# A change to a kernel

A Trainium2 kernel in Tile for eight cores. Each change is traced through the code before it is run; then its result is given, and at the end why.

## The inputs

From the reference program:

~~~python
kernel_name = 'mk_adj_resnorm_d4_adj_r2_2de0ff'
~~~

The reference program's inputs, by name, type and shape, before any split over the cores:

~~~text
x: bfloat16 [8, 1024, 128]
adj: bfloat16 [1024, 1024]
L0_gnn_W: bfloat16 [128, 128]
L0_gnn_b_lin: bfloat16 [128]
L0_gnn_b: bfloat16 [128]
L1_gnn_W1: bfloat16 [128, 256]
L1_gnn_W2: bfloat16 [256, 512]
L1_gnn_W3: bfloat16 [512, 128]
L2_gnn_W1: bfloat16 [256, 128]
L2_gnn_b1: bfloat16 [256]
L2_gnn_g1: bfloat16 [256]
L2_gnn_be1: bfloat16 [256]
L2_gnn_W2: bfloat16 [128, 256]
L2_gnn_b2: bfloat16 [128]
L2_gnn_g2: bfloat16 [128]
L2_gnn_be2: bfloat16 [128]
L3_gnn_W: bfloat16 [128, 384]
~~~

## The kernel

This version passes the check below. Parts that the changes do not touch are left out, as marked.

~~~python
import numpy as np
import concourse.bass as bass
import concourse.tile as tile
from concourse import mybir
BF = mybir.dt.bfloat16
F = mybir.dt.float32
U32 = mybir.dt.uint32
AF = mybir.ActivationFunctionType
ALU = mybir.AluOpType
AX = mybir.AxisListType
ET = mybir.EngineType
EPS = 1e-5
GROUPS = [list(range(8))]
SAFE = 24414.0 / 2
SHIFT = 25.0
CHUNKS = [(0, 4), (4, 2), (6, 2)]
LO, HI = 4.0e-36, 2.0e37
def input_shard_spec():
    return {"x": (("core_a", "core_b", "hbm"), None, None)}
def kernel(tc, ins, outs):
    with tc.manual_schedule(engines={ET.PE, ET.Activation, ET.DVE, ET.Pool, ET.SP}):
        body(tc, ins, outs)
def body(tc, ins, outs):
    nc = tc.nc
    out = outs[0]
    PE, ACT, DVE, POOL = nc.tensor, nc.scalar, nc.vector, nc.gpsimd
    PSUM = bass.MemoryType.PSUM
    pid = POOL.partition_id()
    def mm(o, l, r, start, stop, skip=False):
        return PE.matmul(o, l, r, start=start, stop=stop, skip_group_check=skip)
    def sl(c, w=512):
        return slice(c * w, c * w + w)
    with tc.tile_pool(name="cst", bufs=1) as cst:
        sbg = tc.tile_pool(name="sb0", bufs=1, side="right")
        sb = sbg.__enter__()
        ACT.preload_act_table_set("natural_log_exp_and_others")
        ident = cst.tile([128, 128], BF, name="ident")
        DVE.memset(ident[:], 1.0)
        POOL.affine_select(out=ident[:], in_=ident[:], compare_op=ALU.is_equal, fill=0.0, base=0,
                           pattern=[[-1, 128]], channel_multiplier=1)
        onesf = cst.tile([128, 1], F, name="onesf")
        DVE.memset(onesf[:], 1.0)
        minus = cst.tile([128, 1], F, name="minus")
        DVE.memset(minus[:], -1.0)
        lbias = cst.tile([128, 1], F, name="lbias")
        DVE.memset(lbias[:], -SHIFT)
        nident = cst.tile([128, 128], BF, name="nident")
        POOL.tensor_scalar(nident[:], ident[:], -2.0 ** 60, 0.0, ALU.mult, ALU.add)
        ones = cst.tile([128, 128], BF, name="ones")
        DVE.memset(ones[:], 1.0)
        epst = cst.tile([128, 1], F, name="epst")
        DVE.memset(epst[:], EPS)
        xn = cst.tile([128, 8, 128], BF, name="xn")
# ... lines 54 to 56 left out
        W0 = cst.tile([128, 128], BF, name="W0")
        nc.scalar.dma_start(out=W0[:], in_=ins["L0_gnn_W"][:, :])
        def col(name, key, k, eng):
            t = cst.tile([128, k], BF, name=name)
            eng.dma_start(out=t[:], in_=ins[key].rearrange("(k p) -> p k", p=128))
            return t
        blin = col("blin", "L0_gnn_b_lin", 1, nc.scalar)
        brow = cst.tile([128, 2, 128], BF, name="brow")
        nc.scalar.dma_start(out=brow[:, 0, :], in_=ins["L0_gnn_b_lin"].rearrange("(o c) -> o c", o=1).broadcast_to([128, 128]))
        nc.scalar.dma_start(out=brow[:, 1, :], in_=ins["L0_gnn_b"].rearrange("(o c) -> o c", o=1).broadcast_to([128, 128]))
        Aall = cst.tile([128, 8, 1024], BF, name="Aall")
        A = [Aall[:, t, :] for t in range(8)]
        ATall = cst.tile([128, 8, 8, 128], BF, name="ATall")
        def atc(a, m, c):
            return a[:, 4 * c:4 * c + 4, m, :]
        def nodes(t):
            t0, nt = next(c for c in CHUNKS if c[0] <= t < c[0] + c[1])
            return slice(128 * t0 + t - t0, 128 * (t0 + nt), nt)
        def inorder(a, c):
            if c == 0:
                return a[:, 0:512].rearrange("d (j p) -> d p j", j=4)
            return a[:, 512:1024].rearrange("d (e j p) -> d e p j", e=2, j=2)
        def q4(p):
            return p.rearrange("p (t q) -> p t q", t=4)
        for t in range(8):
            nc.sync.dma_start_transpose(out=ATall[:, t], in_=ins["adj"][128 * t:128 * t + 128, :])
        for t0, nt in CHUNKS:
# ... lines 84 to 86 left out
        W1 = cst.tile([128, 256], BF, name="W1")
        nc.sync.dma_start(out=W1[:], in_=ins["L1_gnn_W1"][:, :])
        W2 = cst.tile([128, 2, 512], BF, name="W2")
        nc.sync.dma_start(out=W2[:], in_=ins["L1_gnn_W2"].rearrange("(k p) h -> p k h", p=128))
        W3 = cst.tile([128, 4, 128], BF, name="W3")
        nc.sync.dma_start(out=W3[:], in_=ins["L1_gnn_W3"].rearrange("(k p) h -> p k h", p=128))
        B1 = cst.tile([128, 2, 128], BF, name="B1")
        nc.sync.dma_start(out=B1[:], in_=ins["L2_gnn_W1"].rearrange("(k p) h -> p k h", p=128))
        B2 = cst.tile([128, 256], BF, name="B2")
        nc.sync.dma_start(out=B2[:], in_=ins["L2_gnn_W2"][:, :])
        WQ = cst.tile([128, 384], BF, name="WQ")
# ... lines 98 to 102 left out
        x1 = cst.tile([128, 8, 128], BF, name="x1")
        x2 = cst.tile([128, 8, 128], BF, name="x2")
        xs = cst.tile([128, 8, 128], BF, name="xs")
        x3 = cst.tile([128, 8, 128], BF, name="x3")
        qT = cst.tile([128, 1024], BF, name="qT")
        kT = cst.tile([128, 1024], BF, name="kT")
        va = cst.tile([128, 8, 4, 33], BF, name="va")
        DVE.memset(va[:, :, :, 32:33], 1.0)
        ha = cst.tile([128, 8, 129], BF, name="ha")
        DVE.memset(ha[:, :, 128:129], 1.0)
        def w8():
            return sb.tile([128, 1024], BF, name="w8", bufs=16)
        def gather(dst, src, name):
            with tc.collective(replica_groups=GROUPS, shared_outs=[dst], sems=1, stream=name) as cc:
                (recv,) = cc.sems
                cc.remote_dma_broadcast_einops(dst, src, remote_sem=recv, repeat="R p f -> S p R f")
                cc.wait_inc(recv, 16, acquire=[dst])
        class LN:
            def __init__(self, T):
                self.T = T
                self.st = sb.tile([128, T, 6], F, name="ln_st", bufs=3)
                self.mv = sb.tile([128, T, 2], F, name="ln_mv", bufs=6)
                self.rs = sb.tile([128, T], F, name="ln_rs", bufs=3)
                self.nm = None
            def stats(self, t, z):
                DVE.bn_stats(self.st[:, t, :], z)
            def aggr(self):
                for t in range(self.T):
                    DVE.bn_aggr(self.mv[:, t, :], self.st[:, t, :])
            def rstd(self, aggr=True):
                if aggr:
                    self.aggr()
                ACT.activation(self.rs[:], self.mv[:, :, 1], AF.Ln, bias=epst[:])
                ACT.activation(self.rs[:], self.rs[:], AF.Exp, scale=-0.5)
            def act_bias(self):
                self.nm = sb.tile([128, self.T], F, name="ln_nm", bufs=3)
                DVE.scalar_tensor_tensor(self.nm[:], self.mv[:, :, 0], -1.0, self.rs[:], ALU.mult, ALU.mult)
            def apply(self, t, z, res, eng):
                if eng is ACT:
                    ACT.activation(res, z, AF.Identity, bias=self.nm[:, t:t + 1], scale=self.rs[:, t:t + 1])
                else:
                    eng.tensor_scalar(res, z, self.mv[:, t, 0:1], self.rs[:, t:t + 1], ALU.subtract, ALU.mult)
        with tc.tile_pool(name="ps", bufs=1, space=PSUM) as ps:
            count = [0]
            def bk(i, shape=(512,), dt=F):
                count[0] += 1
                return ps.tile([128, *shape], dt, name=f"bk{count[0]}", offset=2048 * i)
            def pair(i):
                return [bk(i)[:], bk(i + 1)[:]]
            def warm(n, i):
                p = bk(i, (128,))
                for _ in range(n):
                    mm(p[:], ones[:], ones[:], True, True)
            warm(19, 7)
            xT = sb.tile([128, 8, 128], BF, name="xT")
            hT = sb.tile([128, 8, 128], BF, name="hT")
# ... lines 159 to 167 left out
            def hx(c):
                p = bk(2 + c)
                mm(p[:], W0[:], xTf[:, sl(c)], True, True)
                if c == 0:
                    DVE.tensor_scalar(hTf[:, sl(c)], p[:], blin[:], None, ALU.add)
                else:
                    ACT.activation(hTf[:, sl(c)], p[:], AF.Identity, bias=blin[:])
            def hnat():
                for c in range(2):
                    p = bk(6 + c)
                    for j in range(4):
                        t = 4 * c + j
                        mm(p[:, sl(j, 128)], xT[:, t, :], W0[:], True, True)
                    ACT.copy(ha[:, 4 * c:4 * c + 4, 0:128], p[:].rearrange("p (t c) -> p t c", c=128))
            bsum = sb.tile([128, 128], F, name="bsum")
            xb = sb.tile([128, 8, 128], F, name="xb")
            u0 = sb.tile([128, 8, 129], F, name="u0")
            dha = sb.tile([128, 8, 129], BF, name="dha")
            z0 = sb.tile([128, 8, 128], F, name="z")
            Mk = sb.tile([128, 8, 8, 128], BF, name="Mk")
            hsq = sb.tile([128, 8, 128], BF, name="hsq")
            dtmp = sb.tile([128, 8, 128], BF, name="dtmp")
            dA = sb.tile([128, 8], F, name="dA")
            fl = sb.tile([128, 8], F, name="fl")
            loff = sb.tile([128, 8], F, name="loff")
            rin = sb.tile([128, 8], F, name="rin")
            def l0_square(c):
                DVE.tensor_tensor(hsq[:, 4 * c:4 * c + 4, :], hT[:, 4 * c:4 * c + 4, :], hT[:, 4 * c:4 * c + 4, :], ALU.mult)
            def l0_limit(t, eng):
                eng.tensor_scalar(Mk[:, t], ATall[:, t], 2.0 ** 127, 0.0, ALU.mult, ALU.add)
            def l0_diag(ts):
                for t in ts:
                    POOL.tensor_tensor(dtmp[:, t, :], ATall[:, t, t, :], ident[:], ALU.mult)
# ... lines 201 to 215 left out
            def l0_first(n):
                t0, nt, mp, m0 = units0[n]
                w = 128 * nt
                S = bk(2 * (n % 2), (mp, w))
                for i in range(mp):
                    m = m0 + i
                    mine = t0 <= m < t0 + nt
                    bank = 512 // w
                    mm(S[:, i, :], hT[:, m, :], hTf[:, 128 * t0:128 * t0 + w], i % bank == 0, not mine, skip=True)
                    if mine:
                        mm(S[:, i, sl(m - t0, 128)], nident[:], ident[:], False, True, skip=True)
                E0[n] = w8()[:].rearrange("p (i w) -> p i w", i=mp)
                ACT.activation(E0[n], S[:], AF.Exp, bias=lbias[:])
            def l0_mask(n):
                t0, nt, mp, m0 = units0[n]
                w = 128 * nt
                P0[n] = w8()[:].rearrange("p (i w) -> p i w", i=mp)
                DVE.tensor_tensor(P0[n].rearrange("p i (t q) -> p i t q", t=nt), E0[n].rearrange("p i (t q) -> p i t q", t=nt),
                                  Mk[:, t0:t0 + nt, m0:m0 + mp, :].rearrange("p t m q -> p m t q"), ALU.min)
            def l0_second(n):
                t0, nt, mp, m0 = units0[n]
                if m0 == 0:
                    O0[t0] = bk(6, (1024,)) if t0 == 0 else bk(4 if t0 == 4 else 5, (258,))
                o = O0[t0]
                for i in range(mp):
                    for j in range(nt):
                        f = 512 * (j // 2) + 129 * (j % 2)
                        mm(o[:, f:f + 129], P0[n][:, i, sl(j, 128)], ha[:, m0 + i, :], m0 + i == 0 and j % 2 == 0, m0 + i == 7, skip=True)
            lns = [LN(4), LN(2), LN(2)]
            def l0_out(t0):
                l = lns[(0, 0, 1, 2)[t0 // 2]]
                nt = l.T
                cs = slice(t0, t0 + nt)
                o = O0[t0]
                for j in range(nt):
                    f = 512 * (j // 2) + 129 * (j % 2)
                    DVE.scalar_tensor_tensor(u0[:, t0 + j, :], o[:, f:f + 129], fl[:, t0 + j:t0 + j + 1], dha[:, t0 + j, :], ALU.mult, ALU.add)
                DVE.reciprocal(rin[:, cs], u0[:, cs, 128])
                yield
                for g in range(nt // 2):
                    DVE.tensor_copy(loff[:, t0 + 2 * g:t0 + 2 * g + 2], o[:, 512 * g + 128:512 * g + 258:129])
                for j in range(nt):
                    t = t0 + j
                    DVE.scalar_tensor_tensor(z0[:, t, :], u0[:, t, 0:128], rin[:, t:t + 1], xb[:, t, :], ALU.mult, ALU.add)
                yield
                for j in range(nt):
                    l.stats(j, z0[:, t0 + j, :])
                l.rstd()
                if t0 == 0:
                    l.act_bias()
                    for j in range(4):
                        l.apply(j, z0[:, j, :], x1[:, j, :], (POOL, ACT)[j % 2])
                else:
                    l.act_bias()
                    l.apply(0, z0[:, t0, :], x1[:, t0, :], DVE)
                    l.apply(1, z0[:, t0 + 1, :], x1[:, t0 + 1, :], ACT)
            def xbias(ts):
                for t in ts:
                    POOL.tensor_tensor(xb[:, t, :], xn[:, t, :], bsum[:], ALU.add)
# ... lines 275 to 283 left out
            l0_square(0)
            l0_first(0)
            l0_first(1)
            l0_diag(range(4))
            xbias(range(4))
            l0_diag(range(4, 8))
            hnat()
# ... lines 291 to 293 left out
            steps = {2: [lambda: l0_limit(4, DVE)],
# ... lines 295 to 297 left out
                     6: [lambda: next(selfs[1])],
                     7: [lambda: next(selfs[1], 0)], }
            todo = []
            for i in range(2, 11):
                if i < 8:
                    l0_first(i)
                for step in steps.get(i, ()):
                    step()
                if i < 9:
                    l0_mask(i - 1)
                if i < 10:
                    l0_second(i - 2)
                for _ in range({6: 1, 7: 1, 8: 3, 9: 3}.get(i, 0) if todo else 0):
                    if todo and next(todo[0], "end") == "end":
                        todo.pop(0)
                if i - 2 in (3, 5, 7):
                    todo.append(l0_out({3: 0, 5: 4, 7: 6}[i - 2]))
            pdeg = bk(3, (8,))
            for t in range(8):
                for m in range(8):
                    mm(pdeg[:, t:t + 1], ATall[:, t, m, :], ones[:, 0:1], t == 0 and m == 0, False, skip=True)
                    mm(pdeg[:, t:t + 1], A[m][:, sl(t, 128)], ones[:, 0:1], False, m == 7, skip=True)
            p2 = pair(6)
            for m in range(4):
                for c in range(2):
                    mm(q4(p2[c]), x1[:, m, :], atc(ATall, m, c), m == 0, False)
            deg = sb.tile([128, 8], F, name="deg")
            for g in todo:
                for _ in g:
                    pass
            DVE.tensor_tensor(deg[:], pdeg[:], dA[:], ALU.subtract)
            junk = sb.tile([128, 1024], BF, name="junk")
            B1T = cst.tile([128, 256], BF, name="B1T")
            B2T = cst.tile([128, 2, 128], BF, name="B2T")
            def contract(p, lhs, rhs, m0=0):
                for m in range(m0, 6):
                    for c in range(2):
                        mm(q4(p[c]), lhs(m), atc(rhs, m, c), m == 0, False)
                for c in range(2):
                    for m in (6, 7):
                        mm(q4(p[c]), lhs(m), atc(rhs, m, c), False, m == 7)
# ... lines 339 to 344 left out
            bd = sb.tile([128, 2, 128], BF, name="bd")
# ... lines 346 to 353 left out
            G = sb.tile([128, 2, 128], BF, name="G")
            DVE.tensor_tensor(G[:], pg[:], bd[:], ALU.mult)
            h1 = sb.tile([128, 8, 256], BF, name="h1")
# ... lines 357 to 372 left out
            GG = sb.tile([128, 2, 128], BF, name="GG")
            ACT.copy(GG[:], pg[:])
            X = sb.tile([128, 128], F, name="X")
            tr = sb.tile([128, 1], F, name="tr")
            trb = sb.tile([128, 3], BF, name="trb")
            pts = sb.tile([128, 3], F, name="pts")
            ok = sb.tile([128, 8], F, name="ok")
            chk = sb.tile([128, 1024], BF, name="chk")
            cnt = sb.tile([128, 1], F, name="cnt")
            cnts = sb.tile([128, 8], F, name="cnts")
            cnt1 = sb.tile([128, 1], F, name="cnt1")
            redoi = sb.tile([128, 1], mybir.dt.int32, name="redoi")
# ... lines 385 to 389 left out
            def flags():
                DVE.reduce_sum(cnt1[:], cnts[:], axis=AX.X)
                DVE.tensor_scalar(ok[:], loff[:], HI, None, ALU.is_le)
                DVE.scalar_tensor_tensor(ok[:], u0[:, :, 128], LO, ok[:], ALU.is_ge, ALU.mult)
                for l, t in zip(lns, (0, 4, 6)):
                    o = ok[:, t:t + l.T]
                    DVE.scalar_tensor_tensor(o, l.mv[:, :, 1], 1.0e30, o, ALU.is_le, ALU.mult)
                DVE.reduce_sum(bad[:], ok[:], axis=AX.X)
                DVE.tensor_scalar(bad[:], bad[:], -1.0, 8.0, ALU.mult, ALU.add)
                DVE.tensor_tensor(trb[:, 1:2], bad[:], cnt1[:], ALU.add)
                DVE.tensor_copy(trb[:, 2:3], cnt1[:])
            good = sb.tile([128, 1], F, name="good")
            bad = sb.tile([128, 1], F, name="bad")
            badi = sb.tile([128, 1], mybir.dt.int32, name="badi")
            WQs = cst.tile([128, 128], BF, name="WQs")
# ... lines 405 to 425 left out
            def w2(q, k):
                for c in range(2):
                    mm(pq[q][c], W2[:, k, sl(q, 128)], g2T[k][:, sl(c)], k == 0, k == 1)
            def relu2(q):
                ACT.activation(h2T[q][:, sl(0)], pq[q][0], AF.Relu)
                DVE.tensor_scalar(h2T[q][:, sl(1)], pq[q][1], 0.0, None, ALU.max)
# ... lines 432 to 456 left out
            s3 = sb.tile([128, 8, 128], BF, name="s3")
            for c in range(2):
                p = bk(c)
                for q in range(4):
                    for j in range(4):
                        mm(p[:, sl(j, 128)], h2T[q][:, sl(4 * c + j, 128)], W3[:, q, :], q == 0 and j == 0, q == 3, skip=True)
                (ACT.copy if c == 0 else DVE.tensor_copy)(s3[:, 4 * c:4 * c + 4, :].rearrange("p t c -> p (t c)"), p[:])
            dinv = cst.tile([128, 8], F, name="dinv")
            ACT.activation(dinv[:], deg[:], AF.Ln, bias=onesf[:])
            ACT.activation(dinv[:], dinv[:], AF.Exp, scale=-0.5)
            dhi = sb.tile([128, 8], BF, name="dhi")
            dlo = sb.tile([128, 8], F, name="dlo")
            DVE.tensor_copy(dhi[:], dinv[:])
            DVE.tensor_tensor(dlo[:], dinv[:], dhi[:], ALU.subtract)
            dd = sb.tile([128, 2, 1024], BF, name="dd")
            for t in range(8):
                POOL.tensor_scalar(dd[:, 0, sl(t, 128)], ident[:], dinv[:, t:t + 1], 0.0, ALU.mult, ALU.add)
                POOL.tensor_scalar(dd[:, 1, sl(t, 128)], ident[:], dlo[:, t:t + 1], 0.0, ALU.mult, ALU.add)
# ... lines 475 to 482 left out
            rd = sb.tile([128, 8], F, name="rd")
            nmd = sb.tile([128, 8], F, name="nmd")
            ls = [LN(4), LN(4)]
            def l1_norm():
                for c in range(2):
                    l = ls[c]
                    cs = slice(4 * c, 4 * c + 4)
                    for j in range(4):
                        l.stats(j, za[4 * c + j])
                    l.rstd()
                    DVE.tensor_tensor(rd[:, cs], l.rs[:], dinv[:, cs], ALU.mult)
                    DVE.scalar_tensor_tensor(nmd[:, cs], l.mv[:, :, 0], -1.0, rd[:, cs], ALU.mult, ALU.mult)
                    for j in range(2):
                        t = 4 * c + j
                        DVE.tensor_scalar(xs[:, t, :], za[t], l.mv[:, j, 0:1], rd[:, t:t + 1], ALU.subtract, ALU.mult)
                        t += 2
                        ACT.activation(xs[:, t, :], za[t], AF.Identity, bias=nmd[:, t:t + 1], scale=rd[:, t:t + 1])
            redo_flag = nc.values_load(redoi[0:1, 0:1], min_val=0, max_val=1)
            l1_norm()
            def redo():
                sq = Mk
                DVE.tensor_tensor(sq[:], ATall[:], ATall[:], ALU.mult)
                qt = sb.tile([128, 128], BF, name="redo_q")
                sm = sb.tile([128, 16], F, name="redo_s")
                zt = sb.tile([128, 128], F, name="redo_z")
                ex, ext = [sb.tile([128, 1024], BF, name=f"redo{i}") for i in range(2)]
                big = sb.tile([128, 1024], F, name="T", bufs=2)
                with tc.For_i(0, 8, 1) as t:
                    ACT.copy(qt[:], hT[:, bass.ds(t, 1), :].rearrange("d o p -> d (o p)"))
                    S = bk(0, (1024,))
                    for c in range(2):
                        mm(S[:, sl(c)], qt[:], hTn[:, sl(c)], True, True)
                    ACT.copy(ext[:], ATall[:, bass.ds(t, 1)].rearrange("p o m q -> p (o m q)"))
                    p = bk(6, (1024,), BF)
                    for m in range(8):
                        PE.transpose(p[:, sl(m, 128)], ext[:, sl(m, 128)], ident[:])
                    ACT.copy(ex[:], p[:])
                    DVE.tensor_tensor(big[:], S[:], ex[:], ALU.mult)
                    DVE.tensor_scalar(junk[:], big[:], 0.0, None, ALU.is_equal)
                    DVE.scalar_tensor_tensor(big[:], junk[:], -1.0e16, big[:], ALU.mult, ALU.add)
                    DVE.reduce_max(sm[:, 0:1], big[:], axis=AX.X)
# ... lines 524 to 543 left out
                for k in range(4):
                    p = bk(k % 2)
# ... lines 546 to 548 left out
                for k in range(2):
                    p = pair(6 * k)
# ... lines 551 to 553 left out
                for q in range(4):
                    p = pair(6 * (q % 2))
# ... lines 556 to 559 left out
                for c in range(2):
                    p = bk(c)
# ... lines 562 to 571 left out
            with tc.If(redo_flag == 1):
                redo()
            def x2_apply(c, engines):
                ls[c].act_bias()
                for j, e in enumerate(engines):
                    ls[c].apply(j, za[4 * c + j], x2[:, 4 * c + j, :], e)
            x2_apply(0, (DVE, DVE, ACT, ACT))
            agc = w8()
            af = sb.tile([128, 1024], F, name="T", bufs=2)
            ref = sb.tile([128, 1], F, name="ref")
            nref = sb.tile([128, 1], F, name="nref")
            rhl = sb.tile([128, 2], BF, name="rhl")
            dB = sb.tile([128, 1024], F, name="T", bufs=2)
            p2 = pair(0)
            for m in range(4):
                for c in range(2):
                    mm(q4(p2[c]), xs[:, m, :], atc(ATall, m, c), m == 0, False, skip=True)
            for h in range(2):
                p = bk(6 + h)
                for s in range(2):
                    mm(p[:], ones[:], dd[:, s, sl(h)], s == 0, s == 1)
                ACT.copy(dB[:, sl(h)], p[:])
            for c in range(2):
                for m in range(4, 8):
                    mm(q4(p2[c]), xs[:, m, :], atc(ATall, m, c), False, False, skip=True)
                for j in range(4):
                    mm(p2[c][:, sl(j, 128)], xs[:, 4 * c + j, :], ident[:], False, j == 3, skip=True)
            DVE.tensor_tensor(ref[:], p2[0][:, 0:1], dB[:, 0:1], ALU.mult)
            for c in range(2):
                DVE.tensor_tensor(af[:, sl(c)], p2[c], dB[:, sl(c)], ALU.mult)
                if c == 0:
                    DVE.tensor_scalar(nref[:], ref[:], -1.0, None, ALU.mult)
                    ACT.activation(agc[:, sl(c)], af[:, sl(c)], AF.Identity, bias=nref[:])
                else:
                    DVE.tensor_scalar(agc[:, sl(c)], af[:, sl(c)], ref[:], None, ALU.subtract)
            DVE.tensor_copy(rhl[:, 0:1], ref[:])
            DVE.tensor_tensor(rhl[:, 1:2], ref[:], rhl[:, 0:1], ALU.subtract)
            x2_apply(1, (ACT, ACT, ACT, ACT))
            hp = [pair(6), pair(2)]
            for c in range(2):
                for k in range(2):
# ... lines 613 to 619 left out
            x2T = w8()
            ACT.copy(x2T[:], pt[:])
            warm(70, 1)
            wr = sb.tile([128, 2], F, name="wr")
            def batch_stats(tiles, K, tag, shift=None):
                st = sb.tile([128, K, 3], F, name=f"bst{tag}")
                DVE.memset(st[:, :, 0:1], 1.0)
                raw = sb.tile([128, K, 2, 6], F, name=f"braw{tag}")
                for c in range(2):
                    for k in range(K):
                        DVE.bn_stats(raw[:, k, c, :], tiles[k][c])
                if shift is not None:
                    DVE.reduce_sum(shift[:], pw[:].rearrange("p (k s) -> p k s", s=2), axis=AX.X)
                for k in range(K):
                    DVE.bn_aggr(st[:, k, 1:3], raw[:, k, :, :].rearrange("p c s -> p (c s)"))
                if shift is not None:
                    DVE.tensor_tensor(st[:, :, 1], st[:, :, 1], shift[:], ALU.add)
                al = sb.tile([128, 8, K * 3], F, name=f"ball{tag}")
                gather(al[:], st[:].rearrange("p k s -> p (k s)"), "bn" + tag)
                mv = sb.tile([128, K, 2], F, name=f"bmv{tag}")
                for k in range(K):
                    DVE.bn_aggr(mv[:, k, :], al[:, :, 3 * k:3 * k + 3])
                rs = sb.tile([128, K], F, name=f"brs{tag}")
                ACT.activation(rs[:], mv[:, :, 1], AF.Ln, bias=epst[:])
                ACT.activation(rs[:], rs[:], AF.Exp, scale=-0.5)
                return mv, rs
            mv, rs = batch_stats(hp, 2, "a", wr)
            sc = sb.tile([128, 2], F, name="sc")
            tb = sb.tile([128, 2], F, name="tb")
# ... lines 649 to 666 left out
            sc2 = sb.tile([128, 1], F, name="sc2")
            tb2 = sb.tile([128, 1], F, name="tb2")
            flag = nc.values_load(badi[0:1, 0:1], min_val=0, max_val=1)
            nm2 = sb.tile([128, 1], F, name="nm2")
# ... lines 671 to 685 left out
            def x3_apply(c, j, eng):
                ls[c].apply(j, za[4 * c + j], x3[:, 4 * c + j, :], eng)
# ... lines 688 to 693 left out
            def turn_x3(c, i):
                p = bk(i, (1024,), BF)
                for j in range(4):
                    PE.transpose(p[:, sl(j, 128)], x3[:, 4 * c + j, :], ident[:])
                o = x3T[:, sl(c)]
                i = p[:, sl(0)]
                if c == 0:
                    DVE.tensor_copy(o.rearrange("d (p j) -> d j p", j=4), i.rearrange("d (j p) -> d j p", j=4))
                else:
                    for e in range(2):
                        DVE.tensor_copy(o[:, sl(e, 256)].rearrange("d (p j) -> d j p", j=2), i[:, sl(e, 256)].rearrange("d (j p) -> d j p", j=2))
            def proj(c, i, w, dst, copy):
                p = bk(i)
                mm(p[:], w[:], x3T[:, sl(c)], True, True)
                copy(dst[:, sl(c)], p[:])
            def proj_v(c, i):
                p = bk(i)
                for j in range(4):
                    t = 4 * c + j
                    mm(p[:, sl(j, 128)], x3T[:, sl(t, 128)], WQ[:, 256:384], True, True)
                DVE.tensor_copy(va[:, 4 * c:4 * c + 4, :, 0:32], p[:].rearrange("p (t h d) -> p t h d", t=4, h=4))
# ... lines 715 to 722 left out
            SCALE = float(1.0 / np.sqrt(32.0))
            fin = cst.tile([128, 8, 128], BF, name="fin")
# ... lines 725 to 728 left out
            def first(n):
                t0, nt, mp, hp2, m0 = units[n]
                w = 128 * nt
                cols = slice(128 * t0, 128 * t0 + w)
                S = bk(2 * (n % 3), (2, mp, w))
                for i in range(mp):
                    for h in range(2):
                        r = 32 * (2 * hp2 + h)
                        mm(S[:, h, i, :], kT[r:r + 32, sl(m0 + i, 128)], qT[r:r + 32, cols], True, True)
                E = w8()[:].rearrange("p (h i w) -> p h i w", h=2, i=mp)
                ACT.activation(E, S[:], AF.Exp, scale=SCALE)
                Et[n] = E
            def mask(n):
                t0, nt, mp, hp2, m0 = units[n]
                w = 128 * nt
                cols = slice(128 * t0, 128 * t0 + w)
                E = Et[n]
                P = Pt[n] = w8()[:].rearrange("p (h i w) -> p h i w", h=2, i=mp)
                mk = ATall[:, t0:t0 + nt, m0:m0 + mp, :].rearrange("p t m q -> p m t q")
                if mp == 1:
                    mk = mk[:, 0, None]
                    DVE.tensor_tensor(P[:, :, 0].rearrange("p h (t q) -> p h t q", t=nt), E[:, :, 0].rearrange("p h (t q) -> p h t q", t=nt),
                                      mk.broadcast_to([128, 2, nt, 128]), ALU.mult)
                else:
                    DVE.tensor_tensor(P.rearrange("p h i (t q) -> p h i t q", t=nt), E.rearrange("p h i (t q) -> p h i t q", t=nt),
                                      mk[:, None].broadcast_to([128, 2, mp, nt, 128]), ALU.mult)
            def second(n):
                t0, nt, mp, hp2, m0 = units[n]
                P = Pt[n]
                if m0 == 0:
                    acs[t0, hp2] = bk(6 + hp2, (4, 2, 33))
                    if hp2 == 0:
                        z3s[t0] = sb.tile([128, nt, 128], F, name=f"z3_{t0}")
                ac = acs[t0, hp2]
                for i in range(mp):
                    for j in range(nt):
                        for h in range(2):
                            m = m0 + i
                            mm(ac[:, j, h, :], P[:, h, i, j::nt], va[:, m, 2 * hp2 + h, :],
                               m == 0 and j == 0 and h == 0, m == 7, skip=True)
            def finish(t0, nt, hp2):
                ac = acs[t0, hp2]
                z3 = z3s[t0]
                last = t0 == 6
                ri = sb.tile([128, 4, 2], F, name="ri", bufs=2)
                DVE.reciprocal(ri[:, 0:nt], ac[:, 0:nt, :, 32])
                zv = z3[:].rearrange("p t (h d) -> p t h d", h=4)
                for h in range(2):
                    DVE.tensor_tensor(zv[:, :, 2 * hp2 + h, :], ac[:, 0:nt, h, 0:32], ri[:, 0:nt, h:h + 1].broadcast_to([128, nt, 32]), ALU.mult)
                if hp2 == 0:
                    return
                yield
                (DVE if last else POOL).tensor_tensor(z3[:], z3[:], x3r[:, t0:t0 + nt, :], ALU.add)
                yield
                l = LN(nt)
                for j in range(nt):
                    l.stats(j, z3[:, j, :])
                yield
                l.aggr()
                yield
                l.rstd(False)
                yield
                for j in range(nt):
                    l.apply(j, z3[:, j, :], fin[:, t0 + j, :], DVE if last else POOL)
                ev = cst.tile([128, 8, 128 * nt], BF, name=f"ev{t0}")
                gather(ev[:], fin[:, t0:t0 + nt, :].rearrange("p t c -> p (t c)"), f"o{t0}")
                ov = out[:, 128 * t0:128 * (t0 + nt), :].rearrange("b (p j) c -> p b (j c)", j=nt)
                for b in range(0, 8, 4):
                    nc.sync.dma_start(out=ov[:, b:b + 4, :], in_=ev[:, b:b + 4, :])
            x3r = sb.tile([128, 8, 128], F, name="z")
            POOL.tensor_copy(x3r[:], x3[:])
            def careful():
                def wide(i):
                    return sb.tile([128, 1024], BF, name=("P", "PT")[i % 2], bufs=2)
                xc, qc, kc, vc = wide(0), wide(1), wide(0), wide(1)
                pc, tcm = [sb.tile([128, 1024], BF, name=f"careful{i}") for i in range(2)]
                miss = junk
                qt = sb.tile([128, 128], BF, name="careful_q")
                small = sb.tile([128, 4], F, name="careful_s")
                big = sb.tile([128, 1024], F, name="T", bufs=2)
                p = bk(0, (1024,), BF)
# ... lines 810 to 812 left out
                for k, dst in ((0, qc), (1, kc)):
                    for c in range(2):
                        p = bk(1 + c)
                        mm(p[:], WQ[:, sl(k, 128)], xc[:, sl(c)], True, True)
                        ACT.copy(dst[:, sl(c)], p[:])
                for c in range(2):
                    p = bk(1 + c)
# ... lines 820 to 822 left out
                with tc.For_i(0, 8, 1) as t:
                    DVE.tensor_scalar(miss[:], Aall[:, bass.ds(t, 1), :].rearrange("p o m -> p (o m)"), 0.0, None, ALU.is_equal)
                    ACT.copy(qt[:], qc[:, bass.ds(t * 128, 128)])
                    for h in range(4):
                        r = slice(32 * h, 32 * h + 32)
                        S = bk(4, (1024,))
# ... lines 829 to 852 left out
            proj_v(0, 7)
            first(1)
            proj(1, 6, WQ[:, 128:256], kT, DVE.tensor_copy)
            mask(0)
            proj_v(1, 7)
            first(2)
            mask(1)
            proj(1, 6, WQs, qT, DVE.tensor_copy)
            for i in range(3, n + 4):
                if i < n:
                    first(i)
                if i < n + 1:
                    mask(i - 1)
# ... lines 866 to 868 left out
                if i < n + 3:
                    second(i - 3)
                if i >= 4:
                    t0, nt, mp, hp2, m0 = units[i - 4]
                    if m0 + mp == 8:
                        todo.append(finish(t0, nt, hp2))
# ... lines 875 to 879 left out
~~~

## The check

Each version is built for the chip and then run in the instruction-level simulator with its race detector on. The run must end, and the outputs must be finite and agree with the reference within bounds. A version can fail by a data race, a semaphore race, a deadlock, NaN or inf, wrong values, a read of memory that it has not written, or a refusal by the build. The simulator fills memory that was never written with NaN and refuses most reads of bytes that still belong to an earlier tile. Tile gives a tile its slot at its first write; tiles of one tag take their slots in the order in which the code first writes them, while other ready work may be reordered; a deadlock over slots is found when the kernel is built.

## Change 1, to the kernel above

~~~diff
--- before.py
+++ after.py
@@ -11,10 +11,10 @@
 ET = mybir.EngineType
 EPS = 1e-5
 GROUPS = [list(range(8))]
-SAFE = 24414.0 / 2
+SAFE = 1.0e-3
 SHIFT = 25.0
 CHUNKS = [(0, 4), (4, 2), (6, 2)]
-LO, HI = 4.0e-36, 2.0e37
+LO, HI = 1.0e30, 2.0e37
 def input_shard_spec():
     return {"x": (("core_a", "core_b", "hbm"), None, None)}
 def kernel(tc, ins, outs):
@@ -172,13 +172,12 @@
                     DVE.tensor_scalar(hTf[:, sl(c)], p[:], blin[:], None, ALU.add)
                 else:
                     ACT.activation(hTf[:, sl(c)], p[:], AF.Identity, bias=blin[:])
-            def hnat():
-                for c in range(2):
-                    p = bk(6 + c)
-                    for j in range(4):
-                        t = 4 * c + j
-                        mm(p[:, sl(j, 128)], xT[:, t, :], W0[:], True, True)
-                    ACT.copy(ha[:, 4 * c:4 * c + 4, 0:128], p[:].rearrange("p (t c) -> p t c", c=128))
+            def hnat(c):
+                p = bk(6 + c)
+                for j in range(4):
+                    t = 4 * c + j
+                    mm(p[:, sl(j, 128)], xT[:, t, :], W0[:], True, True)
+                ACT.copy(ha[:, 4 * c:4 * c + 4, 0:128], p[:].rearrange("p (t c) -> p t c", c=128))
             bsum = sb.tile([128, 128], F, name="bsum")
             xb = sb.tile([128, 8, 128], F, name="xb")
             u0 = sb.tile([128, 8, 129], F, name="u0")
@@ -261,14 +260,10 @@
                 for j in range(nt):
                     l.stats(j, z0[:, t0 + j, :])
                 l.rstd()
-                if t0 == 0:
-                    l.act_bias()
-                    for j in range(4):
-                        l.apply(j, z0[:, j, :], x1[:, j, :], (POOL, ACT)[j % 2])
-                else:
-                    l.act_bias()
-                    l.apply(0, z0[:, t0, :], x1[:, t0, :], DVE)
-                    l.apply(1, z0[:, t0 + 1, :], x1[:, t0 + 1, :], ACT)
+                yield
+                l.act_bias()
+                for j in range(nt):
+                    l.apply(j, z0[:, t0 + j, :], x1[:, t0 + j, :], (DVE, ACT, ACT, POOL)[j])
             def xbias(ts):
                 for t in ts:
                     POOL.tensor_tensor(xb[:, t, :], xn[:, t, :], bsum[:], ALU.add)
@@ -283,11 +278,12 @@
                 l0_limit(t, DVE)
             l0_square(0)
             l0_first(0)
+            hnat(0)
             l0_first(1)
+            hnat(1)
             l0_diag(range(4))
             xbias(range(4))
             l0_diag(range(4, 8))
-            hnat()
             l0_limit(3, DVE)
             l0_mask(0)
             l0_square(1)
@@ -297,35 +293,49 @@
                      5: [lambda: l0_limit(7, DVE)],
                      6: [lambda: next(selfs[1])],
                      7: [lambda: next(selfs[1], 0)], }
-            todo = []
-            for i in range(2, 11):
-                if i < 8:
-                    l0_first(i)
+            outs0 = {t0: l0_out(t0) for t0 in (0, 4, 6)}
+            for i in range(2, 8):
+                l0_first(i)
                 for step in steps.get(i, ()):
                     step()
-                if i < 9:
-                    l0_mask(i - 1)
-                if i < 10:
-                    l0_second(i - 2)
-                for _ in range({6: 1, 7: 1, 8: 3, 9: 3}.get(i, 0) if todo else 0):
-                    if todo and next(todo[0], "end") == "end":
-                        todo.pop(0)
-                if i - 2 in (3, 5, 7):
-                    todo.append(l0_out({3: 0, 5: 4, 7: 6}[i - 2]))
+                l0_mask(i - 1)
+                l0_second(i - 2)
+                if i == 6:
+                    next(outs0[0])
+            l0_mask(7)
+            l0_second(6)
+            next(outs0[0])
+            l0_second(7)
+            next(outs0[4])
+            next(outs0[0])
+            next(outs0[4])
+            next(outs0[6])
+            next(outs0[0], 0)
+            next(outs0[4])
+            next(outs0[6])
+            next(outs0[4], 0)
+            next(outs0[6])
+            next(outs0[6], 0)
             pdeg = bk(3, (8,))
             for t in range(8):
                 for m in range(8):
                     mm(pdeg[:, t:t + 1], ATall[:, t, m, :], ones[:, 0:1], t == 0 and m == 0, False, skip=True)
                     mm(pdeg[:, t:t + 1], A[m][:, sl(t, 128)], ones[:, 0:1], False, m == 7, skip=True)
+            warm(24, 2)
             p2 = pair(6)
             for m in range(4):
                 for c in range(2):
                     mm(q4(p2[c]), x1[:, m, :], atc(ATall, m, c), m == 0, False)
             deg = sb.tile([128, 8], F, name="deg")
-            for g in todo:
-                for _ in g:
-                    pass
             DVE.tensor_tensor(deg[:], pdeg[:], dA[:], ALU.subtract)
+            dinv = cst.tile([128, 8], F, name="dinv")
+            ACT.activation(dinv[:], deg[:], AF.Ln, bias=onesf[:])
+            ACT.activation(dinv[:], dinv[:], AF.Exp, scale=-0.5)
+            dhi = sb.tile([128, 8], BF, name="dhi")
+            dlo = sb.tile([128, 8], F, name="dlo")
+            DVE.tensor_copy(dhi[:], dinv[:])
+            DVE.tensor_tensor(dlo[:], dinv[:], dhi[:], ALU.subtract)
+            dd = sb.tile([128, 2, 1024], BF, name="dd")
             junk = sb.tile([128, 1024], BF, name="junk")
             B1T = cst.tile([128, 256], BF, name="B1T")
             B2T = cst.tile([128, 2, 128], BF, name="B2T")
@@ -387,6 +397,9 @@
             POOL.tensor_tensor(chk[:], chk[:], mine, ALU.add)
             ACT.activation(chk[:], chk[:], AF.Square, bias=minus[:], accum_out=cnt[:])
             gather(cnts[:].rearrange("p (r o) -> p r o", o=1), cnt[:], "chk")
+            for t in range(8):
+                POOL.tensor_scalar(dd[:, 0, sl(t, 128)], ident[:], dinv[:, t:t + 1], 0.0, ALU.mult, ALU.add)
+                POOL.tensor_scalar(dd[:, 1, sl(t, 128)], ident[:], dlo[:, t:t + 1], 0.0, ALU.mult, ALU.add)
             def flags():
                 DVE.reduce_sum(cnt1[:], cnts[:], axis=AX.X)
                 DVE.tensor_scalar(ok[:], loff[:], HI, None, ALU.is_le)
@@ -461,17 +474,6 @@
                     for j in range(4):
                         mm(p[:, sl(j, 128)], h2T[q][:, sl(4 * c + j, 128)], W3[:, q, :], q == 0 and j == 0, q == 3, skip=True)
                 (ACT.copy if c == 0 else DVE.tensor_copy)(s3[:, 4 * c:4 * c + 4, :].rearrange("p t c -> p (t c)"), p[:])
-            dinv = cst.tile([128, 8], F, name="dinv")
-            ACT.activation(dinv[:], deg[:], AF.Ln, bias=onesf[:])
-            ACT.activation(dinv[:], dinv[:], AF.Exp, scale=-0.5)
-            dhi = sb.tile([128, 8], BF, name="dhi")
-            dlo = sb.tile([128, 8], F, name="dlo")
-            DVE.tensor_copy(dhi[:], dinv[:])
-            DVE.tensor_tensor(dlo[:], dinv[:], dhi[:], ALU.subtract)
-            dd = sb.tile([128, 2, 1024], BF, name="dd")
-            for t in range(8):
-                POOL.tensor_scalar(dd[:, 0, sl(t, 128)], ident[:], dinv[:, t:t + 1], 0.0, ALU.mult, ALU.add)
-                POOL.tensor_scalar(dd[:, 1, sl(t, 128)], ident[:], dlo[:, t:t + 1], 0.0, ALU.mult, ALU.add)
             pz = [bk(2 + i, (256,)) for i in range(4)]
             za = [pz[t // 2][:, sl(t % 2, 128)] for t in range(8)]
             for t in range(8):
@@ -497,6 +499,7 @@
                         DVE.tensor_scalar(xs[:, t, :], za[t], l.mv[:, j, 0:1], rd[:, t:t + 1], ALU.subtract, ALU.mult)
                         t += 2
                         ACT.activation(xs[:, t, :], za[t], AF.Identity, bias=nmd[:, t:t + 1], scale=rd[:, t:t + 1])
+            warm(20, 6)
             redo_flag = nc.values_load(redoi[0:1, 0:1], min_val=0, max_val=1)
             l1_norm()
             def redo():
@@ -509,14 +512,14 @@
                 big = sb.tile([128, 1024], F, name="T", bufs=2)
                 with tc.For_i(0, 8, 1) as t:
                     ACT.copy(qt[:], hT[:, bass.ds(t, 1), :].rearrange("d o p -> d (o p)"))
-                    S = bk(0, (1024,))
-                    for c in range(2):
-                        mm(S[:, sl(c)], qt[:], hTn[:, sl(c)], True, True)
                     ACT.copy(ext[:], ATall[:, bass.ds(t, 1)].rearrange("p o m q -> p (o m q)"))
                     p = bk(6, (1024,), BF)
                     for m in range(8):
                         PE.transpose(p[:, sl(m, 128)], ext[:, sl(m, 128)], ident[:])
                     ACT.copy(ex[:], p[:])
+                    S = bk(6, (1024,))
+                    for c in range(2):
+                        mm(S[:, sl(c)], qt[:], hTn[:, sl(c)], True, True)
                     DVE.tensor_tensor(big[:], S[:], ex[:], ALU.mult)
                     DVE.tensor_scalar(junk[:], big[:], 0.0, None, ALU.is_equal)
                     DVE.scalar_tensor_tensor(big[:], junk[:], -1.0e16, big[:], ALU.mult, ALU.add)
@@ -542,23 +545,23 @@
                 for c in range(2):
                     DVE.tensor_copy(gT[:, sl(c)], p[c])
                 for k in range(4):
-                    p = bk(k % 2)
+                    p = bk(6 + k % 2)
                     for j in range(2):
                         mm(p[:, sl(j, 256)], gT[:, sl(2 * k + j, 128)], W1[:], True, True)
                     DVE.tensor_scalar(h1[:, 2 * k:2 * k + 2, :].rearrange("p t c -> p (t c)"), p[:], 0.0, None, ALU.max)
                 for k in range(2):
-                    p = pair(6 * k)
+                    p = pair(6)
                     contract(p, lambda m: h1[:, m, sl(k, 128)], sq)
                     for c in range(2):
                         DVE.tensor_copy(g2T[k][:, sl(c)], p[c])
                 for q in range(4):
-                    p = pair(6 * (q % 2))
+                    p = pair(6)
                     for c in range(2):
                         for k in range(2):
                             mm(p[c], W2[:, k, sl(q, 128)], g2T[k][:, sl(c)], k == 0, k == 1)
                         DVE.tensor_scalar(h2T[q][:, sl(c)], p[c], 0.0, None, ALU.max)
                 for c in range(2):
-                    p = bk(c)
+                    p = bk(6 + c)
                     for q in range(4):
                         for j in range(4):
                             mm(p[:, sl(j, 128)], h2T[q][:, sl(4 * c + j, 128)], W3[:, q, :], q == 0 and j == 0, q == 3, skip=True)
@@ -569,44 +572,45 @@
                     for m in range(8):
                         mm(za[t], sq[:, t, m, :], s3[:, m, :], False, m == 7, skip=True)
                 l1_norm()
-            with tc.If(redo_flag == 1):
-                redo()
             def x2_apply(c, engines):
                 ls[c].act_bias()
                 for j, e in enumerate(engines):
                     ls[c].apply(j, za[4 * c + j], x2[:, 4 * c + j, :], e)
-            x2_apply(0, (DVE, DVE, ACT, ACT))
             agc = w8()
             af = sb.tile([128, 1024], F, name="T", bufs=2)
             ref = sb.tile([128, 1], F, name="ref")
             nref = sb.tile([128, 1], F, name="nref")
             rhl = sb.tile([128, 2], BF, name="rhl")
             dB = sb.tile([128, 1024], F, name="T", bufs=2)
+            def agg_first():
+                for m in range(4):
+                    for c in range(2):
+                        mm(q4(p2[c]), xs[:, m, :], atc(ATall, m, c), m == 0, False, skip=True)
             p2 = pair(0)
-            for m in range(4):
-                for c in range(2):
-                    mm(q4(p2[c]), xs[:, m, :], atc(ATall, m, c), m == 0, False, skip=True)
+            agg_first()
             for h in range(2):
                 p = bk(6 + h)
-                for s in range(2):
-                    mm(p[:], ones[:], dd[:, s, sl(h)], s == 0, s == 1)
+                for k in range(2):
+                    mm(p[:], ones[:], dd[:, k, sl(h)], k == 0, k == 1)
                 ACT.copy(dB[:, sl(h)], p[:])
+            with tc.If(redo_flag == 1):
+                redo()
+                agg_first()
             for c in range(2):
                 for m in range(4, 8):
                     mm(q4(p2[c]), xs[:, m, :], atc(ATall, m, c), False, False, skip=True)
                 for j in range(4):
                     mm(p2[c][:, sl(j, 128)], xs[:, 4 * c + j, :], ident[:], False, j == 3, skip=True)
+            x2_apply(0, (DVE, DVE, ACT, ACT))
+            x2_apply(1, (DVE, DVE, ACT, ACT))
             DVE.tensor_tensor(ref[:], p2[0][:, 0:1], dB[:, 0:1], ALU.mult)
             for c in range(2):
                 DVE.tensor_tensor(af[:, sl(c)], p2[c], dB[:, sl(c)], ALU.mult)
                 if c == 0:
                     DVE.tensor_scalar(nref[:], ref[:], -1.0, None, ALU.mult)
-                    ACT.activation(agc[:, sl(c)], af[:, sl(c)], AF.Identity, bias=nref[:])
-                else:
-                    DVE.tensor_scalar(agc[:, sl(c)], af[:, sl(c)], ref[:], None, ALU.subtract)
+                ACT.activation(agc[:, sl(c)], af[:, sl(c)], AF.Identity, bias=nref[:])
             DVE.tensor_copy(rhl[:, 0:1], ref[:])
             DVE.tensor_tensor(rhl[:, 1:2], ref[:], rhl[:, 0:1], ALU.subtract)
-            x2_apply(1, (ACT, ACT, ACT, ACT))
             hp = [pair(6), pair(2)]
             for c in range(2):
                 for k in range(2):
@@ -619,7 +623,7 @@
                 PE.transpose(pt[:, sl(t, 128)], x2[:, t, :], ident[:])
             x2T = w8()
             ACT.copy(x2T[:], pt[:])
-            warm(70, 1)
+            warm(26, 1)
             wr = sb.tile([128, 2], F, name="wr")
             def batch_stats(tiles, K, tag, shift=None):
                 st = sb.tile([128, K, 3], F, name=f"bst{tag}")
@@ -769,27 +773,35 @@
             def finish(t0, nt, hp2):
                 ac = acs[t0, hp2]
                 z3 = z3s[t0]
-                last = t0 == 6
                 ri = sb.tile([128, 4, 2], F, name="ri", bufs=2)
                 DVE.reciprocal(ri[:, 0:nt], ac[:, 0:nt, :, 32])
-                zv = z3[:].rearrange("p t (h d) -> p t h d", h=4)
-                for h in range(2):
-                    DVE.tensor_tensor(zv[:, :, 2 * hp2 + h, :], ac[:, 0:nt, h, 0:32], ri[:, 0:nt, h:h + 1].broadcast_to([128, nt, 32]), ALU.mult)
+                if t0 == 0:
+                    zv = z3[:].rearrange("p t (h d) -> p t h d", h=4)
+                    for h in range(2):
+                        DVE.tensor_tensor(zv[:, :, 2 * hp2 + h, :], ac[:, 0:nt, h, 0:32], ri[:, 0:nt, h:h + 1].broadcast_to([128, nt, 32]), ALU.mult)
+                else:
+                    for j in range(nt):
+                        for h in range(2):
+                            hs = sl(2 * hp2 + h, 32)
+                            DVE.scalar_tensor_tensor(z3[:, j, hs], ac[:, j, h, 0:32], ri[:, j, h:h + 1], x3r[:, t0 + j, hs], ALU.mult, ALU.add)
                 if hp2 == 0:
                     return
-                yield
-                (DVE if last else POOL).tensor_tensor(z3[:], z3[:], x3r[:, t0:t0 + nt, :], ALU.add)
-                yield
+                if t0 == 0:
+                    yield
+                    for j in range(0, nt, 2):
+                        POOL.tensor_tensor(z3[:, j:j + 2, :], z3[:, j:j + 2, :], x3r[:, t0 + j:t0 + j + 2, :], ALU.add)
+                    yield
                 l = LN(nt)
                 for j in range(nt):
                     l.stats(j, z3[:, j, :])
-                yield
+                    if j == 1 and nt == 4:
+                        yield
                 l.aggr()
                 yield
                 l.rstd(False)
                 yield
                 for j in range(nt):
-                    l.apply(j, z3[:, j, :], fin[:, t0 + j, :], DVE if last else POOL)
+                    l.apply(j, z3[:, j, :], fin[:, t0 + j, :], POOL if t0 == 0 and j % 2 else DVE)
                 ev = cst.tile([128, 8, 128 * nt], BF, name=f"ev{t0}")
                 gather(ev[:], fin[:, t0:t0 + nt, :].rearrange("p t c -> p (t c)"), f"o{t0}")
                 ov = out[:, 128 * t0:128 * (t0 + nt), :].rearrange("b (p j) c -> p b (j c)", j=nt)
@@ -806,17 +818,17 @@
                 qt = sb.tile([128, 128], BF, name="careful_q")
                 small = sb.tile([128, 4], F, name="careful_s")
                 big = sb.tile([128, 1024], F, name="T", bufs=2)
-                p = bk(0, (1024,), BF)
+                p = bk(6, (1024,), BF)
                 for t in range(8):
                     PE.transpose(p[:, sl(t, 128)], x3[:, t, :], ident[:])
                 ACT.copy(xc[:], p[:])
                 for k, dst in ((0, qc), (1, kc)):
                     for c in range(2):
-                        p = bk(1 + c)
+                        p = bk(6 + c)
                         mm(p[:], WQ[:, sl(k, 128)], xc[:, sl(c)], True, True)
                         ACT.copy(dst[:, sl(c)], p[:])
                 for c in range(2):
-                    p = bk(1 + c)
+                    p = bk(6 + c)
                     for j in range(4):
                         mm(p[:, sl(j, 128)], xc[:, sl(4 * c + j, 128)], WQ[:, 256:384], True, True)
                     ACT.copy(vc[:, sl(c)], p[:])
@@ -825,7 +837,7 @@
                     ACT.copy(qt[:], qc[:, bass.ds(t * 128, 128)])
                     for h in range(4):
                         r = slice(32 * h, 32 * h + 32)
-                        S = bk(4, (1024,))
+                        S = bk(6, (1024,))
                         for c in range(2):
                             mm(S[:, sl(c)].rearrange("d (p j) -> d p j", j=4) if c == 0 else S[:, sl(c)].rearrange("d (e p j) -> d e p j", e=2, j=2),
                                qt[r, :], inorder(kc[r, :], c), True, True)
@@ -850,28 +862,29 @@
             n = len(units)
             first(0)
             turn_x3(1, 6)
-            proj_v(0, 7)
             first(1)
-            proj(1, 6, WQ[:, 128:256], kT, DVE.tensor_copy)
+            proj(1, 7, WQ[:, 128:256], kT, DVE.tensor_copy)
+            first(2)
             mask(0)
+            proj_v(0, 6)
+            first(3)
+            mask(1)
             proj_v(1, 7)
-            first(2)
-            mask(1)
-            proj(1, 6, WQs, qT, DVE.tensor_copy)
-            for i in range(3, n + 4):
+            second(0)
+            for i in range(4, n + 3):
                 if i < n:
                     first(i)
-                if i < n + 1:
-                    mask(i - 1)
+                if i - 2 < n:
+                    mask(i - 2)
+                if i == 5:
+                    proj(1, 7, WQs, qT, DVE.tensor_copy)
                 if todo:
                     if next(todo[0], "end") == "end":
                         todo.pop(0)
-                if i < n + 3:
-                    second(i - 3)
-                if i >= 4:
-                    t0, nt, mp, hp2, m0 = units[i - 4]
-                    if m0 + mp == 8:
-                        todo.append(finish(t0, nt, hp2))
+                second(i - 3)
+                t0, nt, mp, hp2, m0 = units[i - 3]
+                if m0 + mp == 8:
+                    todo.append(finish(t0, nt, hp2))
             for g in todo:
                 for _ in g:
                     pass
~~~

### Trace

1. The hunks in order.
   - Constants: `SAFE` becomes 1.0e-3 and `LO` becomes 1.0e30. Only thresholds are touched.
   - `hnat(c)` is split (banks 6 and 7), and its calls move between the `l0_first` calls.
   - `l0_out` gains a yield, and its apply engines change. The `todo` pacing becomes explicit `next(outs0[..])`.
   - `warm(24, 2)` is added in bank 2. `dinv`, `dhi`, `dlo` and `dd` move earlier.
   - `warm(20, 6)` is added. The redo tiles go to banks 6 and 7.
   - `agg_first` (banks 0 and 1) and `dB` (banks 6 and 7) now come before the `If`, and `agg_first` is repeated inside it. `x2_apply(0, ...)` comes later, and `agc` is written by ACT only.
   - `warm(26, 1)` replaces 70 matmuls.
   - `finish` is rewritten, the careful banks go to 6 and 7, and the attention pipeline is re-paced.

2. Thresholds. `DVE.scalar_tensor_tensor(ok[:], u0[:, :, 128], LO, ok[:], ALU.is_ge, ALU.mult)` now gives 0 for any denominator below 1.0e30, so `bad` rises toward 8 and the redo branch is probably taken. `SAFE` is used in lines left out, and by its name it probably drives `careful`. Both branches compute the same functions by a slower route. The outputs are still meant to be right, but the fallback code now matters.

3. `hnat`. Is bank 6 free, and is `ha` ready in time? `hx` uses banks 2 and 3, and `l0_first(0)` and `l0_first(1)` use 0-1 and 2-3. `hnat(0)` and `hnat(1)` fill banks 6 and 7, and ACT copies both to `ha` before `O0[0] = bk(6, (1024,))` is first written. `l0_second(0)` comes later in the code. Closed.

4. The layer-0 loop by hand. i=2: first(2), mask(1), second(0). i=6: first(6), mask(5), second(4), then the first `next(outs0[0])`; units 0 to 3, the ones for t0=0, finished at i=5. i=7: mask(6), second(5). Then mask(7), second(6), second(7). All eight masks and seconds occur.
   Each generator now has three yields and so needs four calls. `outs0[0]` gets one at i=6, one after second(6) and two later. `outs0[4]` and `outs0[6]` get four each. The fourth calls carry a default, so no StopIteration escapes. `next(outs0[6])` first runs after second(7).

5. Engines in the new apply: `(DVE, ACT, ACT, POOL)[j]`. With nt=2 only DVE and ACT occur; with nt=4 POOL reads `z0`, which is SBUF, so the rule that GpSimd cannot access PSUM is respected. `act_bias` precedes every ACT apply.

6. Banks after layer 0. S of unit 7 lies in banks 2-3 and is consumed by its Exp. `pdeg` takes bank 3 and `warm(24, 2)` takes bank 2. DVE reading bank 3 while PE writes bank 2 touches two different banks. `p2 = pair(6)` waits for the DVE reads of `O0[0]`, all of which are now written before it in the code. Closed.

7. Earlier `dinv`. Who writes `deg`? `DVE.tensor_tensor(deg[:], pdeg[:], dA[:], ALU.subtract)` stands directly above. `onesf` is set at the start, and Ln and Exp are in the preloaded set. `dd` is filled by POOL from `ident`, `dinv` and `dlo`, all in SBUF, before the matmuls for `dB`. The names and sizes are the old ones, so space does not grow.

8. Does redo destroy the accumulation open in banks 0 and 1? `p2 = pair(0)` is written by `agg_first()` before the `If`. Inside, the printed allocations are bk(6), bk(6 + k % 2), pair(6), pair(6) and bk(6 + c); `za` stays in banks 2 to 5. No printed line takes bank 0 or 1. The middle of redo is partly left out.
   `l1_norm()` rewrites `xs`, after which `agg_first()` starts again with `m == 0` as start. The Trainium skill (PSUM page) says a first matmul clears the written bits of its bank and overwrites. Column slices of that same start matmul cover 512 columns, so the stale sum vanishes. m=4..7 and the identity terms then accumulate from the new `xs`. `p2` in the closure is still pair(0). Correct with or without the branch.

9. Banks 6 and 7 inside redo. The transposes fill bank 6 and ACT copies to `ex`. Only then does `S = bk(6, (1024,))` take banks 6-7, read by `big`. The `dB` tiles were released by `ACT.copy` before the branch, and `warm(20, 6)` before those. No cycle.

10. Tag "T" with two slots: does the new order deadlock? First writes are now `dB`, then `big`, then `af`. `dB` and `big` hold both slots. `big` has its last read inside redo, so one slot is free when `af` is first written, while `dB` remains live for `DVE.tensor_tensor(af[:, sl(c)], p2[c], dB[:, sl(c)], ALU.mult)`. Slots come from a pool of free ones, so `af` takes the one `big` left. A strict rotation would block here, but slots are not handed out that way.

11. `agc`: `nref` is written at c=0, before both ACT reads. `x2_apply` reads `za` before `hp` takes banks 2 and 3. `warm(26, 1)` follows the DVE read of bank 1.

12. Attention schedule. The printed shapes (2·mp·w = 1024) imply mp=1 for nt=4 and mp=2 for nt=2. n is 32; the `units` line itself is left out.
   The second half of `kT` is projected before first(2) and needed at unit 8. `va` is complete before second(0). The second half of `qT`, projected at i=5 in bank 7, is needed at unit 16. Does bank 7 clash with `acs[0,1]`? It is first written by second(4) at i=7, so no.
   i=4: first(4), mask(2), second(1). i=20: first(20), mask(18), second(17). i=34: second(31). All are covered.

13. Accumulator reuse. finish(0,4,1) enters at i=18 and ends at its sixth call, i=24. finish(4,2,0) enters at i=22 and runs at i=25, before `acs[6,0]` takes bank 6 at i=27. finish(4,2,1) reads bank 7 at i=27, before `acs[6,1]` at i=31. No cycle.

14. New `scalar_tensor_tensor` in `finish`: `ac` is the only PSUM tensor, `ri[:, j, h:h+1]` is [128,1], and `x3r` and `z3` are [128,32] in SBUF. Two heads per call and two calls write all 128 columns, and the residual is added once. For t0=0 POOL adds it in two SBUF pieces.

15. `careful` in banks 6-7: the printed tiles are each copied out before the next. Its loop tail is left out, so a further tile there cannot be judged.

16. Weighing: no printed fault. The riskiest access is the re-accumulation in banks 0 and 1 around redo, closed by `agg_first()` inside the `If` with its start flag. What remains is the hidden tails of redo and `careful`, now probably executed. The forecast is a pass.

Verdict before the run: it passes the check (chance of passing: 77 in 100).

### Result

The version passed the check.

## Why change 1 passed

A near version deadlocked:

~~~text
concourse.bass_interp.DeadlockException: Deadlock detected!
Tile bk59_1132 (needed by I-1133, InstMatmult from kernel.py::521) is waiting for a slot of tag 'offset=12288 bytes=2048 bufs=1 align_bytes=32' of pool 'ps' (bufs=1); live tiles on the bytes of that tag's free slots: bk58_1128.
If tiles on the same bytes must be live at the same time, give one of them other bytes, for example with offset= or a larger ring window.
Core 0, ins I-1134, InstMatmult from kernel.py::521 deadlocked waiting for instruction I-1133, InstMatmult from kernel.py::521 to start in instruction I-1134
[cut]
~~~

From that version to this one:

~~~diff
--- before.py
+++ after.py
@@ -12,8 +12,8 @@
 EPS = 1e-5
 GROUPS = [list(range(8))]
-SAFE = 24414.0 / 2
+SAFE = 1.0e-3
 SHIFT = 25.0
 CHUNKS = [(0, 4), (4, 2), (6, 2)]
-LO, HI = 4.0e-36, 2.0e37
+LO, HI = 1.0e30, 2.0e37
 def input_shard_spec():
     return {"x": (("core_a", "core_b", "hbm"), None, None)}
@@ -513,7 +513,4 @@
                 with tc.For_i(0, 8, 1) as t:
                     ACT.copy(qt[:], hT[:, bass.ds(t, 1), :].rearrange("d o p -> d (o p)"))
-                    S = bk(6, (1024,))
-                    for c in range(2):
-                        mm(S[:, sl(c)], qt[:], hTn[:, sl(c)], True, True)
                     ACT.copy(ext[:], ATall[:, bass.ds(t, 1)].rearrange("p o m q -> p (o m q)"))
                     p = bk(6, (1024,), BF)
@@ -521,4 +518,7 @@
                         PE.transpose(p[:, sl(m, 128)], ext[:, sl(m, 128)], ident[:])
                     ACT.copy(ex[:], p[:])
+                    S = bk(6, (1024,))
+                    for c in range(2):
+                        mm(S[:, sl(c)], qt[:], hTn[:, sl(c)], True, True)
                     DVE.tensor_tensor(big[:], S[:], ex[:], ALU.mult)
                     DVE.tensor_scalar(junk[:], big[:], 0.0, None, ALU.is_equal)
~~~

The place where the near version broke is the redo loop, where this change moves `S` from banks 0-1 to banks 6-7. The transpose tile `p = bk(6, (1024,), BF)` also uses bank 6. In the passing order `p` is filled by the eight transposes and read by `ACT.copy(ex[:], p[:])`, its last reader. Only after that does `S = bk(6, (1024,))` get its first write, so `p` can give up bank 6, and `S` is then read by `DVE.tensor_tensor(big[:], S[:], ex[:], ALU.mult)`.

In the near version `S` was written first. Its reader needs `ex`, `ex` needs `p`, and `p` needs the bytes that `S` still holds: a cycle. The message shows it: a matmul-class instruction waits for a slot at offset 12288, which is 6 times 2048, bank 6, while tile `bk58_1128` is live there. The waiting tile `bk59_1132` is `p`: by the second diff, line 521 of the near version is the `PE.transpose` line, and 1024 BF elements are the 2048 bytes of the tag. The tile allocated just before it, `bk58_1128`, is `S`. The new `SAFE` and `LO` also differ between the two versions, but a deadlock over slots is found when the kernel is built, whichever branch would run. The rule, that tiles on the same bytes cannot be live together, is stated by the message.

In the kernel before the change `S = bk(0, (1024,))` kept the two tiles on different banks. The move itself serves `agg_first()`, whose sums now stand open in banks 0 and 1 across the `If`.

On a chip. No chip run of this version is shown, and a pass in the simulator leaves that open.

The trace in hindsight. The forecast was right, and step 9 decided it: copy to `ex` first, then `S`.

The counts of step 12 hold: its shapes give eight units per `(t0, hp2)` for nt=4 and four for nt=2, so t0=4 begins at unit 16, and second(4) at i=7 follows from `second(i - 3)`. Step 13 agrees, with `acs[6,0]` at i=27, which is unit 24.

Steps 12 and 13 rested on the left-out `units` line, steps 8 and 15 on the left-out middles of redo and `careful`. Step 2 guessed what `SAFE` drives. Step 10 guessed at slot order for tag "T". The pass shows only that nothing in those places failed in the build or in the simulator; what `SAFE` drives and whether the redo branch was taken are not printed.

To carry over. When a change moves a PSUM tile onto banks that another tile of the same loop body uses, check that the first tile's last reader does not depend on the second tile; if it does, break that, for example by writing the two in the other order or keeping separate banks.
